# A change to a kernel

A Trainium2 kernel in raw Bass. Each change is traced through the code before it is run; then its result is given, and at the end why.

## The inputs

From the reference program:

~~~python
kernel_name = 'mk_decoder_preln_d2_seqx_r4_8694d9'
~~~

The reference program's inputs, by name, type and shape:

~~~text
x: float32 [8, 256, 256]
ctx_2048: float32 [8, 256, 512]
mask_BxS2_fk1: float32 [8, 256]
mask_BxS2_if0: int32 [8, 256]
L0_attn_Wq: float32 [256, 256]
L0_attn_Wk: float32 [256, 256]
L0_attn_Wv: float32 [256, 256]
L0_attn_Wo: float32 [256, 256]
L0_attn_bo: float32 [256]
L0_xattn_W_src: float32 [512, 512]
L0_xattn_b_src: float32 [512]
L0_xattn_W_tgt: float32 [256, 256]
L0_xattn_b_tgt: float32 [256]
L0_xattn_W_out: float32 [256, 512]
L0_xattn_b_out: float32 [256]
L0_ffn_w_router: float32 [256, 8]
L0_ffn_b_router: float32 [8]
L0_ffn_w1: float32 [8, 256, 1024]
L0_ffn_b1: float32 [8, 1024]
L0_ffn_w2: float32 [8, 1024, 256]
L0_ffn_b2: float32 [8, 256]
L1_attn_Wq: float32 [256, 256]
L1_attn_Wk: float32 [256, 256]
L1_attn_Wv: float32 [256, 256]
L1_attn_Wo: float32 [256, 256]
L1_xattn_W_in: float32 [256, 256]
L1_xattn_b_in: float32 [256]
L1_xattn_g_res: float32 [256]
L1_xattn_g_init: float32 [512]
L1_ffn_gate_w: float32 [8, 256]
L1_ffn_gate_b: float32 [8]
L1_ffn_expert_w: float32 [8, 256, 256]
L1_ffn_expert_b: float32 [8, 256]
~~~

## The kernel

This version passes the check below. Parts that the changes do not touch are left out, as marked.

~~~python
from contextlib import ExitStack
import concourse.bass as bass
from concourse import mybir
F32 = mybir.dt.float32
BF16 = mybir.dt.bfloat16
I32 = mybir.dt.int32
U32 = mybir.dt.uint32
ALU = mybir.AluOpType
ACT = mybir.ActivationFunctionType
X = mybir.AxisListType.X
P = 128
NB = 8
S = 256
TB = S // P
D = 256
DT = D // P
DC = 512
CT = DC // P
PAIRS = NB // 2
NE = 8
CAP = int(1.25 * NB * S / NE)
F = 1024
FT = F // P
XH, XD = 8, 32
# ... lines 25 to 33 left out
        self.sem, self.per = sem, per
# ... lines 35 to 38 left out
    def __init__(self, sems, per, first=0):
        self.sems, self.per, self.first = sems, per, first
# ... lines 41 to 43 left out
class OwnSignal:
    def __init__(self, sem, per):
        self.sem, self.per = sem, per
    def __call__(self, b, j=None):
        return self.sem, b[1] * self.per + (self.per if j is None else j)
class OwnHalfSignal:
    def __init__(self, sems, per):
        self.sems, self.per = sems, per
    def __call__(self, b, j=None):
        return self.sems[b[1]], self.per if j is None else j
def finish(eng, own):
    for s in own:
        for sem, count in [(s.sem, 2 * s.per)] if isinstance(s, OwnSignal) else [(x, s.per) for x in s.sems]:
            eng.wait_ge(sem, count)
            eng.sem_clear(sem)
def tile_of(b):
    i, h = b
    return i * (2 * TB) + h * TB
def decoder(nc, a):
    with ExitStack() as ctx:
        def sb(name, shape, dt=F32):
            return ctx.enter_context(nc.sbuf_tensor(name, shape, dt))
        def sem(name):
            return ctx.enter_context(nc.semaphore(name))
        g = {}
        bank = [[ctx.enter_context(nc.psum_tensor(f"bank{h}{k}", [P, 512], F32)) for k in range(4)]
                for h in range(2)]
        g["bank"] = bank
        g["x_all"] = sb("x_all", [P, NB * TB, D])
        g["depool_all"] = sb("depool_all", [P, NB * TB, D])
        g["choice_w"] = sb("choice_w", [P, NB * TB, 2])
        g["choice_row"] = sb("choice_row", [P, NB * TB, 2], U32)
        g["identf"] = sb("identf", [P, P])
        g["identb"] = sb("identb", [P, P], BF16)
# ... lines 78 to 82 left out
        g["s_l1"] = sem("layer1_constants_loaded")
        for name, per, first in (("sent", 64, 32), ("p_in", 32, 0), ("got_in", 64, 0)):
            g[name] = HalfSignal([sem(f"{name}{h}") for h in range(2)], per, first)
        g["slots"] = nc.dram_tensor("slots", (NE * CAP, D), F32, kind="Internal").ap()
        g["expert_rows"] = nc.dram_tensor("expert_rows", (NE * CAP, D), F32, kind="Internal").ap()
# ... lines 88 to 101 left out
def norm_stats(dve, x, stats, mv, var, got, b, scale_add=(1.0, LN_EPS)):
# ... lines 103 to 107 left out
        dve.bn_aggr(mv[h][:, t, :], stats[h][:, t, :]).then_inc(got["mv"].sem, 1)
    dve.wait_ge(*got["mv"](b))
    dve.tensor_scalar(var[h][:, :], mv[h][:, :, 1], *scale_add, ALU.mult, ALU.add).then_inc(got["var"].sem, 1)
def norm_apply(dve, x, xn, mv, rstd, got, b):
    h = b[1]
    dve.wait_ge(*got["rstd"](b))
    for t in range(TB):
        dve.tensor_scalar(xn[h][:, t, :], x(t), mv[h][:, t, 0:1], rstd[h][:, t:t + 1],
                          ALU.subtract, ALU.mult).then_inc(got["xn"].sem, 1)
def transpose_rows(pe, out, rows, ident, cols=DT):
    for c in range(cols):
        for t in range(TB):
            last = pe.transpose(out[:, c * S + t * P:c * S + (t + 1) * P], rows[:, t, c * P:(c + 1) * P], ident[:, :])
    return last
def layer0(nc, a, g, used):
    with ExitStack() as ctx:
        def sb(name, shape, dt=F32):
            return ctx.enter_context(nc.sbuf_tensor(name, shape, dt))
        def sb2(name, shape, dt=F32):
            return [sb(f"{name}{h}", shape, dt) for h in range(2)]
        def sem(name):
            used.append(ctx.enter_context(nc.semaphore(name)))
            return used[-1]
        def sig(name, per):
# ... lines 132 to 142 stand in the diff
        def norm_signals(name):
            return {"stats": own(name + "_stats", TB), "mv": own(name + "_mv", TB), "var": sig(name + "_var", 1),
                    "rstd": sig(name + "_rstd", 1), "xn": sig(name + "_xn", TB), "xt": sig(name + "_xt_psum", 1),
                    "xts": sig(name + "_xt", 1)}
        bank, x_all = g["bank"], g["x_all"]
        identf, identb = g["identf"], g["identb"]
        qv_w = sb("qv_w", [P, DT, 512])
        k_w = sb("k_w", [P, DT, D])
        lin_out_w = sb("lin_out_w", [P, DT, D])
        src_w = sb("src_w", [P, CT, 512])
        tgt_w = sb("tgt_w", [P, DT, D])
        out_w = sb("out_w", [P, 2 * DT, D])
        router_w = sb("router_w", [P, DT, NE])
# ... lines 156 to 160 left out
        router_b = sb("router_b", [P, NE])
        before = sb("before", [P, P])
        beforeb = sb("beforeb", [P, P], BF16)
        onesb = sb("onesb", [P, P], BF16)
        idle = sb("idle_a", [P, 6])
        mhalf = sb("mhalf", [P, TB])
        zeros = sb("zeros", [P, 1280])
        expert_ids = sb("expert_ids", [P, 4, NE])
# ... lines 169 to 174 stand in the diff
        krec, qrec = sb2("krec", [P, DT]), sb2("qrec", [P, TB])
        v_lin, kN = sb2("v_lin", [P, TB, D]), sb2("kN", [P, TB, D])
# ... lines 177 to 188 left out
        logit = sb2("logit", [P, TB, NE])
        top, topi = sb2("top", [P, TB, 8]), sb2("topi", [P, TB, 8], U32)
        topf = sb2("topf", [P, TB, 2])
        tope, tsum = sb2("tope", [P, TB, 8]), sb2("tsum", [P, TB])
        ntop = sb2("ntop", [P, TB])
        oneh = sb2("oneh", [P, TB, 2, NE])
        ohb = sb2("ohb", [P, TB, NE], BF16)
        carry = sb("carry", [P, NE])
        taken = sb2("taken", [P, TB, NE])
        posm, pos = sb2("posm", [P, TB, 2, NE]), sb2("pos", [P, TB, 2])
        keep, over = sb2("keep", [P, TB, 2]), sb2("over", [P, TB, 2])
        rowf, posc = sb2("rowf", [P, TB, 2]), sb2("posc", [P, TB, 2])
# ... lines 201 to 207 stand in the diff
        key_psum, qv_psum = sig("key_psum", 1), sig("qv_psum", TB)
        kmax_r, qmax_r = sig("kmax_r", 2), sig("qmax_r", 2)
        kexp, qexp, vlin_r = sig("kexp", DT), sig("qexp", TB), sig("vlin_r", TB)
# ... lines 211 to 213 left out
        rec_r, kvo_psum, kvo_r = own("rec_r", 3), sig("kvo_psum", 1), sig("kvo_r", DT)
        lin_psum, xb1 = sig("lin_psum", 1), sig("x_plus_lin_bias", 1)
        x1 = own("x1_ready", TB)
# ... lines 217 to 219 left out
        sc_psum, smax_r, nmax_r = turns("scores_psum", 4), own_turns("smax_r", 4), turns("nmax_r", 4)
        pexp, pT_psum, pT_a, pT_v = turns("pexp", 4 * GH), turns("probsT_psum", 4), turns("probsT_act", 4), turns("probsT_dve", 4)
# ... lines 222 to 247 stand in the diff
            (g["qkv_w"][:, :, 2 * D:3 * D], a["L1_attn_Wv"].rearrange(KT, p=P)), (g["attn_out_w"][:, :, :], a["L1_attn_Wo"].rearrange(KT, p=P)),
            (g["win_w"][:, :, :], a["L1_xattn_W_inT"].rearrange(KT, p=P)), (g["gate_w"][:, :, :], a["L1_ffn_gate_wT"].rearrange(KT, p=P)),
            (g["rope_cos"][:, :, :], a["c_cos"].rearrange("(t p) n -> p t n", p=P)),
            (g["rope_sin"][:, :, :], a["c_sin"].rearrange("(t p) n -> p t n", p=P)),
            (g["b_in"][:, :], a["L1_xattn_b_in"].partition_broadcast(P)), (g["gate_b"][:, :], a["L1_ffn_gate_b"].partition_broadcast(P)),
            (g["g_res"][:, :], a["L1_xattn_g_resC"]), (g["expert_b"][:, :, :], a["L1_ffn_expert_bC"]),
# ... lines 254 to 260 stand in the diff
        def _(sp):
            def load_src(n, h):
                sp.dma_start(src[h][:, :, :], a["ctxT"][bass.ds(n * DC, DC), :].rearrange("(c p) s -> p c s", p=P)).then_inc(src_in.sems[h], 16)
# ... lines 264 to 271 stand in the diff
                for h in range(2):
                    sp.wait_ge(*xq_r((i, h)))
                    sp.wait_ge(*xv_r((i, h)))
                    sp.wait_ge(*mb_r((i, h)))
                    load_src(i * 2 + (h + 2), h)
        @block.gpsimd
        def _(pool):
            pool.memset(zeros[:, :], 0.0).then_inc(s_zero, 1)
            pool.memset(mhalf[:, :], -0.5).then_inc(s_set, 1)
            pool.memset(onesb[:, :], 1.0).then_inc(s_set, 1)
            pool.memset(carry[:, :], 0.0).then_inc(s_set, 1)
            pool.iota(expert_ids[:, :, :], [[0, 4], [1, NE]], base=0, channel_multiplier=0,
                      allow_small_or_imprecise_dtypes=True).then_inc(s_set, 1)
            pool.wait_ge(s_zero, 1)
            for q in range(4):
# ... lines 287 to 299 stand in the diff
                    x = x_all[:, bass.ds(tile_of(b), TB), :]
                    pool.wait_ge(*N1["xn"](b))
                    pool.tensor_tensor(idle[:, 2 * 0 + b[1]:2 * 0 + b[1] + 1], mhalf[:, 0:1], mhalf[:, 0:1], ALU.add).then_inc(idle_r.sem, 1)
# ... lines 303 to 308 stand in the diff
                    pool.wait_ge(*src_in(b))
                    for t in range(TB):
                        pool.tensor_tensor(xv[h][:, t, :], vb[h][:, t, :], mask_col[h][:, t:t + 1].broadcast_to([P, D]),
                                           ALU.mult).then_inc(xv_r.sem, 1)
                for b in B:
                    x = x_all[:, bass.ds(tile_of(b), TB), :]
                    pool.wait_ge(*N2["xn"](b))
                    pool.tensor_tensor(idle[:, 2 * 1 + b[1]:2 * 1 + b[1] + 1], mhalf[:, 0:1], mhalf[:, 0:1], ALU.add).then_inc(idle_r.sem, 1)
# ... lines 317 to 354 stand in the diff
                    h = b[1]
                    act.wait_ge(*kmax_r(b))
                    for c in range(DT):
                        act.activation(kE[h][:, c, :], bank[h][1][:, c * S:(c + 1) * S], ACT.Exp, bias=kmax[h][:, c:c + 1],
                                       accum_out=ksum[h][:, c:c + 1]).then_inc(kexp.sem, 1)
                for b in B:
                    h = b[1]
                    act.wait_ge(*qmax_r(b))
                    for t in range(TB):
                        act.activation(qE[h][:, t, :], bank[h][2 + t][:, 0:D], ACT.Exp, bias=qmax[h][:, t:t + 1],
# ... lines 365 to 370 stand in the diff
                    evac(ctxT[b[1]][:, :, :].rearrange("p a c -> p (a c)"), bank[b[1]][2][:, :], [ctx_psum(b)], ctx_r.sem)
                for b in B:
                    evac(xnT[b[1]][:, :], bank[b[1]][2][:, :], [N2["xt"](b)], N2["xts"].sem)
                def exps(b, ch):
                    h = b[1]
                    act.wait_ge(*nmax_r(b, ch + 1))
                    for j in range(GH):
                        act.activation(probs[h][:, j, :], bank[h][j // 2][:, (j % 2) * S:(j % 2 + 1) * S], ACT.Exp,
                                       bias=nmax[h][:, ch, j:j + 1], scale=XD ** -0.5, accum_out=den[h][:, ch, j:j + 1]).then_inc(pexp.sems[h], 1)
# ... lines 380 to 385 left out
                for b in B:
# ... lines 387 to 405 stand in the diff
                for b in B:
                    h = b[1]
                    pe.wait_ge(*N1["xts"](b))
                    for c in range(DT):
                        for k in range(DT):
                            last = pe.matmul(bank[h][1][:, c * S:(c + 1) * S], k_w[:, k, c * P:(c + 1) * P],
                                             xnT[h][:, k * S:(k + 1) * S], start=(k == 0), stop=(k == DT - 1))
                    last.then_inc(key_psum.sem, 1)
                    for t in range(TB):
                        for k in range(DT):
# ... lines 416 to 421 stand in the diff
                    for t in range(TB):
                        for c in range(DT):
# ... lines 424 to 429 stand in the diff
                for b in B:
# ... lines 431 to 433 left out
                    for e in range(DT):
                        for t in range(TB):
# ... lines 436 to 441 stand in the diff
                    for d in range(DT):
                        for e in range(DT):
                            last = pe.matmul(bank[h][3][:, d * D:(d + 1) * D], ctxT[h][:, e, d * P:(d + 1) * P], lin_out_w[:, e, :],
# ... lines 445 to 470 left out
                    transpose_rows(pe, bank[b[1]][2], xn[b[1]], identf).then_inc(N2["xt"].sem, 1)
# ... lines 472 to 531 left out
                for b in B:
                    h = b[1]
                    pe.wait_ge(*updT_r(b))
                    for t in range(TB):
                        for k in range(2 * DT):
                            left = (xnT if k < DT else updT)[h]
                            last = pe.matmul(bank[h][1][:, t * D:(t + 1) * D], left[:, (k % DT) * S + t * P:(k % DT) * S + (t + 1) * P],
                                             out_w[:, k, :], start=(k == 0), stop=(k == 2 * DT - 1))
# ... lines 540 to 546 stand in the diff
                    for t in range(TB):
                        for k in range(DT):
# ... lines 549 to 579 stand in the diff
                    h = b[1]
# ... lines 581 to 586 stand in the diff
                    dve.tensor_copy(kN[h][:, :, :].rearrange("p t d -> p (t d)"), bank[h][1][:, :]).then_inc(kN_r.sem, 1)
                    dve.wait_ge(*qexp(b))
                    dve.reciprocal(krec[h][:, :], ksum[h][:, :]).then_inc(rec_r.sem, 1)
                    dve.reciprocal(qrec[h][:, :], qsum[h][:, :]).then_inc(rec_r.sem, 1)
                    dve.wait_ge(*rec_r(b, 2))
                    dve.tensor_scalar(qrec[h][:, :], qrec[h][:, :], 0.25 / D, None, ALU.mult).then_inc(rec_r.sem, 1)
                for b in B:
                    h = b[1]
                    dve.wait_ge(*kvo_psum(b))
                    for d in range(DT):
                        dve.tensor_scalar(kvo[h][:, d, :], bank[h][3][:, d * D:(d + 1) * D], krec[h][:, d:d + 1], None,
                                          ALU.mult).then_inc(kvo_r.sem, 1)
                for b in B:
                    h = b[1]
                    dve.wait_ge(*src_in(b))
                    dve.tensor_scalar(mask_bias[h][:, :], mask_row[h][:, :], 0.0, NEG, ALU.is_equal, ALU.mult).then_inc(mb_r.sem, 1)
                for b in B:
# ... lines 604 to 607 left out
                    for t in range(TB):
                        dve.scalar_tensor_tensor(xt(b)(t), bank[h][1][:, t * D:(t + 1) * D], qrec[h][:, t:t + 1], xt(b)(t),
                                                 ALU.mult, ALU.add).then_inc(x1.sem, 1)
                for b in B:
                    dve.wait_ge(*x1(b))
# ... lines 613 to 618 stand in the diff
                    for c in range(DT):
                        dve.scalar_tensor_tensor(xk[h][:, c, :], bank[h][0][:, c * S:(c + 1) * S], key_b[:, c:c + 1], mask_row[h][:, :],
                                                 ALU.add, ALU.mult).then_inc(xk_r.sem, 1)
                    dve.wait_ge(*xv_psum(b))
                    dve.tensor_tensor(vb[h][:, :, :], bank[h][3][:, :].rearrange("p (t d) -> p t d", t=TB),
                                      val_b[:, :].unsqueeze(1).broadcast_to([P, TB, D]), ALU.add).then_inc(vb_r.sem, 1)
                for b in B:
                    h = b[1]
                    dve.wait_ge(*xq_psum(b))
                    for c in range(DT):
                        dve.scalar_tensor_tensor(xq[h][:, c, :], bank[h][1][:, c * S:(c + 1) * S], tgt_b[:, c:c + 1], mask_row[h][:, :],
                                                 ALU.add, ALU.mult).then_inc(xq_r.sem, 1)
# ... lines 631 to 657 left out
                for b in B:
# ... lines 659 to 661 left out
                    x = x_all[:, bass.ds(tile_of(b), TB), :]
                    dve.tensor_tensor(x, bank[h][1][:, :].rearrange("p (t d) -> p t d", t=TB), x, ALU.add).then_inc(x2.sem, TB)
                for b in B:
                    dve.wait_ge(*x2(b))
# ... lines 666 to 732 stand in the diff
            return ctx.enter_context(nc.sbuf_tensor(name, shape, dt))
        def sb2(name, shape, dt=F32):
            return [sb(f"{name}{h}", shape, dt) for h in range(2)]
        def sem(name):
            used.append(ctx.enter_context(nc.semaphore(name)))
            return used[-1]
        def sig(name, per):
            return Signal(sem(name), per)
        def turns(name, per):
            return HalfSignal([sem(f"{name}{h}") for h in range(2)], per)
        bank, identf = g["bank"], g["identf"]
        w1, w2 = sb2("w1", [P, DT, F]), sb2("w2", [P, FT, D])
        b1, b2 = sb2("b1", [P, FT]), sb2("b2", [P, D])
        rows, rowsT = sb2("rows", [P, len(SLOTS), D]), sb2("rowsT", [P, DT, CAP])
# ... lines 747 to 750 left out
        g_init, mhalf = sb("g_init", [P, D]), sb("mhalf_m", [P, TB])
# ... lines 752 to 759 left out
        s_const, s_set, s_cast = sem("experts_constants_loaded"), sem("m_memsets_done"), sem("m_cast")
# ... lines 761 to 772 left out
        n_const = 16 * 3
        EDGE_J = 5
        block = ctx.enter_context(nc.Block())
        slots, expert_rows = g["slots"], g["expert_rows"]
# ... lines 777 to 838 left out
        def _(act):
            KT = "(c p) n -> p c n"
# ... lines 841 to 982 left out
def layer1(nc, a, g, used):
    with ExitStack() as ctx:
        def sb(name, shape, dt=F32):
            return ctx.enter_context(nc.sbuf_tensor(name, shape, dt))
        def sb2(name, shape, dt=F32):
            return [sb(f"{name}{h}", shape, dt) for h in range(2)]
        def sem(name):
            used.append(ctx.enter_context(nc.semaphore(name)))
            return used[-1]
        def sig(name, per):
            return Signal(sem(name), per)
        def turns(name, per):
            return HalfSignal([sem(f"{name}{h}") for h in range(2)], per)
        dve_own, early_own = [], []
        idle_r, idle_gr = OwnSignal(sem("pool_idle_b"), 1), OwnSignal(sem("pool_idle_gather"), 1)
        def own(name, per):
            dve_own.append(OwnSignal(sem(name), per))
            return dve_own[-1]
# ... lines 1001 to 1006 left out
        def norm_signals(name, own=own):
# ... lines 1008 to 1010 left out
        bank, x_all, identf, identb = g["bank"], g["x_all"], g["identf"], g["identb"]
        NG = RH // GH
# ... lines 1013 to 1016 left out
        mhalf = sb("mhalf_b", [P, TB])
        rows_i, wts = sb2("rows_i", [P, TB * 2], U32), sb2("wts", [P, TB, 2])
        got = sb2("got", [P, TB * 2, D])
        stats, mv = sb2("stats_b", [P, TB, 6]), sb2("mv_b", [P, TB, 2])
        var, rstd = sb2("var_b", [P, TB]), sb2("rstd_b", [P, TB])
        xn, xnT = sb2("xn_b", [P, TB, D]), sb2("xnT_b", [P, DT * S])
# ... lines 1023 to 1034 left out
        idle, idle_v = sb("idle", [P, 4]), sb("idle_v", [P, 2 * NG])
# ... lines 1036 to 1043 left out
        s_half, s_zero, s_set, s_const, s_cast = sem("minus_half_set"), sem("pads_zeroed"), sem("b_memsets_done"), sem("causal_loaded"), sem("causal_cast")
# ... lines 1045 to 1107 left out
            def body(i, last_turn):
                B, after = [(i, 0), (i, 1)], [(i + 1, 0), (i + 1, 1)]
                if not last_turn:
                    for b in after:
                        gather(b)
                for b in B:
                    power(var, rstd, N5["var"](b), N5["rstd"].sem, b)
                    x = x_all[:, bass.ds(tile_of(b), TB), :]
                    pool.wait_ge(*N5["xn"](b))
                    pool.tensor_tensor(idle[:, 2 + b[1]:3 + b[1]], mhalf[:, 0:1], mhalf[:, 0:1], ALU.add).then_inc(idle_r.sem, 1)
                    pool.tensor_tensor(x, x, g["depool_all"][:, bass.ds(tile_of(b), TB), :], ALU.add).then_inc(xd.sem, 1)
                for b in B:
                    power(var, rstd, N6["var"](b), N6["rstd"].sem, b)
                finish(pool, [idle_r])
                if not last_turn:
                    for b in after:
                        power(var, rstd, N4["var"](b), N4["rstd"].sem, b)
                    finish(pool, [idle_gr])
# ... lines 1126 to 1221 left out
                transpose_rows(pe, bank[b[1]][0], xn[b[1]], identf).then_inc(N4["xt"].sem, 1)
# ... lines 1223 to 1312 left out
                    transpose_rows(pe, bank[b[1]][k], xn[b[1]], identf).then_inc(N["xt"].sem, 1)
# ... lines 1314 to 1377 left out
            def xt(b):
                return lambda t: x_all[:, bass.ds(tile_of(b) + t, 1), :].rearrange("p a d -> p (a d)")
            def choices(b):
                h = b[1]
                dve.tensor_copy(rows_i[h][:, :].rearrange("p (t k) -> p t k", k=2), g["choice_row"][:, bass.ds(tile_of(b), TB), :]).then_inc(idx_r.sem, 1)
                dve.tensor_copy(wts[h][:, :, :], g["choice_w"][:, bass.ds(tile_of(b), TB), :]).then_inc(wts_r.sem, 1)
# ... lines 1384 to 1544 left out
    pos = np.arange(S, dtype=np.float32)
# ... lines 1546 to 1559 left out
    decay, first = float(np.exp(-dt)), float(np.exp(logp))
# ... lines 1561 to 1609 left out
~~~

## The check

Each version is built for the chip and then run in the instruction-level simulator with its race detector on. The run must end, and the outputs must be finite and agree with the reference within bounds. A version can fail by a data race, a semaphore race, a deadlock, NaN or inf, wrong values, a read of memory that it has not written, or a refusal by the build. The simulator fills memory that was never written with NaN and refuses most reads of bytes that still belong to an earlier tile. The race detector takes semaphore waits and drains, with what follows from them, as order. Queue order serves between TensorE's matmuls and transposes, except in the row-tile case below; on another engine it does not order a compute instruction's write after an earlier compute instruction's read, whatever the distance. It also counts as data races, when nothing orders them, two engines on one PSUM bank and 32-partition quadrant, reads included; two matmuls from different row tiles of one tiling mode into one bank and quadrant; and two Pool instructions in which different Q7 cores both read or both write the same 16 partitions, the cores being counted from each operand's start partition. A wait on an engine's compute instruction covers its earlier compute instructions. Most reads of SBUF or PSUM bytes last written under another tensor's name are refused, padding included.

## Change 1, to the kernel above

~~~diff
--- before.py
+++ after.py
@@ -132,11 +132,14 @@
             return Signal(sem(name), per)
         def turns(name, per):
             return HalfSignal([sem(f"{name}{h}") for h in range(2)], per)
-        dve_own = []
-        idle_r = OwnSignal(sem("pool_idle"), 3)
+        dve_own, late_own = [], []
+        idle_r, idle_sr = OwnSignal(sem("pool_idle"), 2), OwnSignal(sem("pool_idle_slots"), 1)
         def own(name, per):
             dve_own.append(OwnSignal(sem(name), per))
             return dve_own[-1]
+        def late(name, per):
+            late_own.append(OwnSignal(sem(name), per))
+            return late_own[-1]
         def own_turns(name, per):
             dve_own.append(OwnHalfSignal([sem(f"{name}{h}") for h in range(2)], per))
             return dve_own[-1]
@@ -169,6 +172,7 @@
         stats, mv = sb2("stats", [P, TB, 6]), sb2("mv", [P, TB, 2])
         var, rstd = sb2("var", [P, TB]), sb2("rstd", [P, TB])
         xn, xnT = sb2("xn", [P, TB, D]), sb2("xnT", [P, DT * S])
+        routed = sb2("routed", [P, TB, D])
         kE, qE = sb2("kE", [P, DT, S]), sb2("qE", [P, TB, D])
         kmax, ksum = sb2("kmax", [P, DT]), sb2("ksum", [P, DT])
         qmax, qsum = sb2("qmax", [P, TB]), sb2("qsum", [P, TB])
@@ -201,7 +205,8 @@
         slotf = sb2("slotf", [P, TB, 2])
         slot = sb2("slot", [P, 2 * TB], U32)
         wk, ws = sb2("wk", [P, TB, 2]), sb2("ws", [P, TB])
-        s_const, s_x, s_cast = sem("layer0_constants_loaded"), sem("x_loaded"), sem("constants_cast")
+        s_first, s_const, s_cast = sem("first_constants_loaded"), sem("layer0_constants_loaded"), sem("constants_cast")
+        s_x, s_rest = sem("first_x_loaded"), sem("other_x_loaded")
         s_zero, s_set = sem("zeros_set"), sem("memsets_done")
         src_in = HalfSignal([sem(f"src_loaded{h}") for h in range(2)], 48)
         N1, N2, N3 = norm_signals("n1"), norm_signals("n2"), norm_signals("n3")
@@ -222,26 +227,32 @@
         den_r, pnorm = own_turns("den_r", 4), turns("probs_normed", 4)
         updT_psum, updT_r = sig("updT_psum", 1), sig("updT_r", 1)
         xb2, xo_psum, x2 = sig("x_plus_out_bias", 1), sig("xout_psum", 1), own("x2_ready", TB)
-        lg_psum, lg_r, top_r, topi_r = sig("logit_psum", 1), own("logit_r", 1), own("top_r", TB), own("topi_r", TB)
-        topf_r, oh_r, ohb_r = own("topf_r", 2), own("oneh_r", 2 * TB), sig("ohb_r", 1)
-        cnt_psum, taken_r, carry_r = sig("count_psum", 1), own("taken_r", 1), own("carry_r", 1)
-        posm_r, pos_r, route_r = own("posm_r", 2), own("pos_r", 1), own("route_r", 8)
+        lg_psum, lg_r, top_r, topi_r = sig("logit_psum", 1), late("logit_r", 1), late("top_r", TB), late("topi_r", TB)
+        topf_r, oh_r, ohb_r = late("topf_r", 2), late("oneh_r", 2 * TB), sig("ohb_r", 1)
+        cnt_psum, taken_r, carry_r = sig("count_psum", 1), late("taken_r", 1), sig("carry_r", 1)
+        posm_r, pos_r, route_r = late("posm_r", 2), late("pos_r", 1), late("route_r", 8)
         texp, slot_r, ntop_r = sig("texp", TB), sig("slot_r", 1), sig("ntop_r", 1)
         sent = g["sent"]
-        wgt_r = own("weights_r", 5)
+        wgt_r = late("weights_r", 5)
         block = ctx.enter_context(nc.Block())
         def load(eng, out, src_ap, s, bc=False):
             eng.dma_start(out, src_ap.partition_broadcast(P) if bc else src_ap).then_inc(s, 16)
         KT = "(c p) n -> p c n"
-        const_loads = [
-            (qv_w[:, :, 0:D], a["L0_attn_Wq"].rearrange(KT, p=P)), (qv_w[:, :, D:2 * D], a["L0_attn_Wv"].rearrange(KT, p=P)),
-            (k_w[:, :, :], a["L0_attn_Wk"].rearrange(KT, p=P)), (lin_out_w[:, :, :], a["L0_attn_Wo"].rearrange(KT, p=P)),
-            (src_w[:, :, :], a["L0_xattn_W_srcT"].rearrange(KT, p=P)), (tgt_w[:, :, :], a["L0_xattn_W_tgtT"].rearrange(KT, p=P)),
-            (out_w[:, :, :], a["L0_xattn_W_outT"].rearrange(KT, p=P)), (router_w[:, :, :], a["L0_ffn_w_router"].rearrange(KT, p=P)),
+        sync_loads = [
+            (k_w[:, :, :], a["L0_attn_Wk"].rearrange(KT, p=P)), (qv_w[:, :, 0:D], a["L0_attn_Wq"].rearrange(KT, p=P)),
+            (qv_w[:, :, D:2 * D], a["L0_attn_Wv"].rearrange(KT, p=P)),
+        ]
+        first_loads = [
+            (identf[:, :], a["c_ident"]),
             (lin_b[:, :], a["L0_attn_bo"].partition_broadcast(P)), (val_b[:, :], a["L0_xattn_b_src"][D:2 * D].partition_broadcast(P)),
             (out_b[:, :], a["L0_xattn_b_out"].partition_broadcast(P)), (router_b[:, :], a["L0_ffn_b_router"].partition_broadcast(P)),
             (key_b[:, :], a["L0_xattn_b_srcC"][:, 0:DT]), (tgt_b[:, :], a["L0_xattn_b_tgtC"]),
-            (before[:, :], a["c_before"]), (identf[:, :], a["c_ident"]),
+        ]
+        const_loads = [
+            (lin_out_w[:, :, :], a["L0_attn_Wo"].rearrange(KT, p=P)),
+            (src_w[:, :, :], a["L0_xattn_W_srcT"].rearrange(KT, p=P)), (tgt_w[:, :, :], a["L0_xattn_W_tgtT"].rearrange(KT, p=P)),
+            (out_w[:, :, :], a["L0_xattn_W_outT"].rearrange(KT, p=P)), (router_w[:, :, :], a["L0_ffn_w_router"].rearrange(KT, p=P)),
+            (before[:, :], a["c_before"]),
         ]
         layer1_loads = [
             (g["qkv_w"][:, :, 0:D], a["L1_attn_Wq"].rearrange(KT, p=P)), (g["qkv_w"][:, :, D:2 * D], a["L1_attn_Wk"].rearrange(KT, p=P)),
@@ -254,7 +265,7 @@
             (g["expert_w"][:, :, :], a["L1_ffn_expert_wT"].rearrange(KT, p=P)),
         ]
         g["n_l1"] = 16 * len(layer1_loads)
-        n_const = 16 * len(const_loads)
+        n_first, n_const = 16 * len(sync_loads + first_loads), 16 * len(const_loads)
         x_tiles = a["x"].rearrange("(t p) d -> p t d", p=P)
         slots = g["slots"]
         @block.sync
@@ -264,8 +275,8 @@
                 sp.dma_start(mask_row[h][:, :], a["mask"][bass.ds(n * S, S)].partition_broadcast(P)).then_inc(src_in.sems[h], 16)
                 sp.dma_start(mask_col[h][:, :], a["maskC"][:, bass.ds(n * TB, TB)]).then_inc(src_in.sems[h], 16)
             sp.dma_start(x_all[:, 0:4, :], x_tiles[:, 0:4, :]).then_inc(s_x, 16)
-            for out, src_ap in const_loads[:8]:
-                sp.dma_start(out, src_ap).then_inc(s_const, 16)
+            for out, src_ap in sync_loads:
+                sp.dma_start(out, src_ap).then_inc(s_first, 16)
             for h in range(2):
                 load_src(h, h)
             with sp.Fori(0, PAIRS - 1) as i:
@@ -287,13 +298,25 @@
                 pool.dma_start(slots[q * 5 * P:(q + 1) * 5 * P, :].rearrange("(p r) d -> p (r d)", p=P),
                                zeros[:, :]).then_inc(sent.sems[q % 2], 16)
             pool.wait_ge(s_set, 4)
-            pool.wait_ge(s_const, n_const)
-            pool.wait_ge(s_x, 64)
+            pool.wait_ge(s_first, n_first)
+            pool.wait_ge(s_x, 16)
             def power(N, b):
                 pool.wait_ge(*N["var"](b))
                 pool.tensor_tensor(rstd[b[1]][:, :], var[b[1]][:, :], mhalf[:, :], ALU.pow).then_inc(N["rstd"].sem, 1)
-            with pool.Fori(0, PAIRS) as i:
-                B = [(i, 0), (i, 1)]
+            def to_slots(b):
+                h = b[1]
+                pool.wait_ge(*slot_r(b))
+                pool.wait_ge(sent.sems[0], sent.first)
+                pool.wait_ge(sent.sems[1], sent.first)
+                pool.tensor_tensor(idle[:, 4 + h:5 + h], mhalf[:, 0:1], mhalf[:, 0:1], ALU.add).then_inc(idle_sr.sem, 1)
+                for t in range(TB):
+                    for k in range(2):
+                        pool.indirect_dma_start(
+                            out=slots, out_offset=bass.IndirectOffsetOnAxis(ap=slot[h][:, 2 * t + k:2 * t + k + 1], axis=0),
+                            in_=routed[h][:, t, :], in_offset=None, bounds_check=NE * CAP - 1, oob_is_err=False,
+                        ).then_inc(sent.sems[h], 16)
+            def body(i, first_turn):
+                B, last = [(i, 0), (i, 1)], [(i - 1, 0), (i - 1, 1)]
                 for b in B:
                     power(N1, b)
                 for b in B:
@@ -303,6 +326,10 @@
                     pool.tensor_tensor(x, x, lin_b[:, :].unsqueeze(1).broadcast_to([P, TB, D]), ALU.add).then_inc(xb1.sem, 1)
                 for b in B:
                     power(N2, b)
+                if not first_turn:
+                    for b in last:
+                        to_slots(b)
+                    finish(pool, [idle_sr])
                 for b in B:
                     h = b[1]
                     pool.wait_ge(*vb_r(b))
@@ -317,38 +344,35 @@
                     pool.tensor_tensor(x, x, out_b[:, :].unsqueeze(1).broadcast_to([P, TB, D]), ALU.add).then_inc(xb2.sem, 1)
                 for b in B:
                     power(N3, b)
-                for b in B:
-                    h = b[1]
-                    pool.wait_ge(*slot_r(b))
-                    pool.wait_ge(sent.sems[0], sent.first)
-                    pool.wait_ge(sent.sems[1], sent.first)
-                    pool.tensor_tensor(idle[:, 2 * 2 + b[1]:2 * 2 + b[1] + 1], mhalf[:, 0:1], mhalf[:, 0:1], ALU.add).then_inc(idle_r.sem, 1)
-                    for t in range(TB):
-                        for k in range(2):
-                            pool.indirect_dma_start(
-                                out=slots, out_offset=bass.IndirectOffsetOnAxis(ap=slot[h][:, 2 * t + k:2 * t + k + 1], axis=0),
-                                in_=xn[h][:, t, :], in_offset=None, bounds_check=NE * CAP - 1, oob_is_err=False,
-                            ).then_inc(sent.sems[h], 16)
                 finish(pool, [idle_r])
+            body(0, True)
+            pool.wait_ge(s_rest, 48)
+            with pool.Fori(1, PAIRS) as i:
+                body(i, False)
+            for h in range(2):
+                to_slots((PAIRS - 1, h))
             for h in range(2):
                 pool.wait_ge(*sent((PAIRS - 1, h)))
         @block.scalar
         def _(act):
+            for out, src_ap in first_loads:
+                act.dma_start(out, src_ap).then_inc(s_first, 16)
+            for out, src_ap in const_loads:
+                act.dma_start(out, src_ap).then_inc(s_const, 16)
             for q in range(1, 4):
-                act.dma_start(x_all[:, 4 * q:4 * q + 4, :], x_tiles[:, 4 * q:4 * q + 4, :]).then_inc(s_x, 16)
-            for out, src_ap in const_loads[8:]:
-                act.dma_start(out, src_ap).then_inc(s_const, 16)
-            act.wait_ge(s_const, n_const)
-            act.activation(identb[:, :], identf[:, :], ACT.Copy).then_inc(s_cast, 1)
-            act.activation(beforeb[:, :], before[:, :], ACT.Copy).then_inc(s_cast, 1)
-            for out, src_ap in layer1_loads:
-                act.dma_start(out, src_ap).then_inc(g["s_l1"], 16)
+                act.dma_start(x_all[:, 4 * q:4 * q + 4, :], x_tiles[:, 4 * q:4 * q + 4, :]).then_inc(s_rest, 16)
             def evac(out, psum, waits, done):
                 for w in waits:
                     act.wait_ge(*w)
                 act.activation(out, psum, ACT.Copy).then_inc(done, 1)
-            with act.Fori(0, PAIRS) as i:
-                B = [(i, 0), (i, 1)]
+            def top_exps(b):
+                h = b[1]
+                act.wait_ge(*ntop_r(b))
+                for t in range(TB):
+                    act.activation(tope[h][:, t, :], top[h][:, t, :], ACT.Exp, bias=ntop[h][:, t:t + 1],
+                                   accum_out=tsum[h][:, t:t + 1]).then_inc(texp.sem, 1)
+            def body(i, first_turn):
+                B, last = [(i, 0), (i, 1)], [(i - 1, 0), (i - 1, 1)]
                 for b in B:
                     evac(xnT[b[1]][:, :], bank[b[1]][0][:, :], [N1["xt"](b)], N1["xts"].sem)
                 for b in B:
@@ -365,6 +389,9 @@
                                        accum_out=qsum[h][:, t:t + 1]).then_inc(qexp.sem, 1)
                     for t in range(TB):
                         act.activation(v_lin[h][:, t, :], bank[h][2 + t][:, D:2 * D], ACT.Copy).then_inc(vlin_r.sem, 1)
+                if not first_turn:
+                    for b in last:
+                        top_exps(b)
                 for b in B:
                     evac(qT[b[1]][:, :], bank[b[1]][0][:, :], [qT_psum(b)], qT_r.sem)
                 for b in B:
@@ -387,19 +414,32 @@
                     evac(updT[b[1]][:, :], bank[b[1]][2][:, :], [updT_psum(b)], updT_r.sem)
                 for b in B:
                     evac(xnT[b[1]][:, :], bank[b[1]][0][:, :], [N3["xt"](b)], N3["xts"].sem)
-                for b in B:
-                    h = b[1]
-                    act.wait_ge(*ntop_r(b))
-                    for t in range(TB):
-                        act.activation(tope[h][:, t, :], top[h][:, t, :], ACT.Exp, bias=ntop[h][:, t:t + 1],
-                                       accum_out=tsum[h][:, t:t + 1]).then_inc(texp.sem, 1)
+            body(0, True)
+            act.wait_ge(s_first, n_first)
+            act.wait_ge(s_const, n_const)
+            act.activation(identb[:, :], identf[:, :], ACT.Copy).then_inc(s_cast, 1)
+            act.activation(beforeb[:, :], before[:, :], ACT.Copy).then_inc(s_cast, 1)
+            for out, src_ap in layer1_loads:
+                act.dma_start(out, src_ap).then_inc(g["s_l1"], 16)
+            with act.Fori(1, PAIRS) as i:
+                body(i, False)
+            for h in range(2):
+                top_exps((PAIRS - 1, h))
         @block.tensor
         def _(pe):
-            pe.wait_ge(s_const, n_const)
-            pe.wait_ge(s_cast, 2)
+            pe.wait_ge(s_first, n_first)
             pe.wait_ge(s_set, 4)
-            with pe.Fori(0, PAIRS) as i:
-                B = [(i, 0), (i, 1)]
+            def counts(b):
+                h = b[1]
+                o = bank[h][0]
+                pe.wait_ge(*ohb_r(b))
+                pe.matmul(o[:, 0:NE], beforeb[:, :], ohb[h][:, 0, :], start=True, stop=True)
+                pe.matmul(o[:, NE:2 * NE], onesb[:, :], ohb[h][:, 0, :], start=True, stop=False)
+                pe.matmul(o[:, NE:2 * NE], beforeb[:, :], ohb[h][:, 1, :], start=False, stop=True)
+                pe.matmul(o[:, 2 * NE:3 * NE], onesb[:, :], ohb[h][:, 0, :], start=True, stop=False)
+                pe.matmul(o[:, 2 * NE:3 * NE], onesb[:, :], ohb[h][:, 1, :], start=False, stop=True).then_inc(cnt_psum.sem, 1)
+            def body(i, first_turn):
+                B, last_pair = [(i, 0), (i, 1)], [(i - 1, 0), (i - 1, 1)]
                 for b in B:
                     pe.wait_ge(*N1["xn"](b))
                     transpose_rows(pe, bank[b[1]][0], xn[b[1]], identf).then_inc(N1["xt"].sem, 1)
@@ -416,6 +456,9 @@
                             last = pe.matmul(bank[h][2 + t][:, :], xnT[h][:, k * S + t * P:k * S + (t + 1) * P],
                                              qv_w[:, k, :], start=(k == 0), stop=(k == DT - 1))
                         last.then_inc(qv_psum.sem, 1)
+                if not first_turn:
+                    for b in last_pair:
+                        counts(b)
                 for b in B:
                     h = b[1]
                     pe.wait_ge(*kexp(b))
@@ -424,6 +467,9 @@
                             last = pe.transpose(bank[h][1][:, t * D + c * P:t * D + (c + 1) * P],
                                                 kE[h][:, c, t * P:(t + 1) * P], identf[:, :])
                     last.then_inc(kN_psum.sem, 1)
+                if not first_turn:
+                    for b in last_pair:
+                        pe.wait_ge(*carry_r(b))
                 for b in B:
                     pe.wait_ge(*qexp(b))
                     transpose_rows(pe, bank[b[1]][0], qE[b[1]], identf).then_inc(qT_psum.sem, 1)
@@ -436,6 +482,8 @@
                             last = pe.matmul(bank[h][2][:, e * D:(e + 1) * D], v_lin[h][:, t, e * P:(e + 1) * P], kN[h][:, t, :],
                                              start=(t == 0), stop=(t == TB - 1))
                     last.then_inc(ctx_psum.sem, 1)
+                if first_turn:
+                    pe.wait_ge(s_const, n_const)
                 for b in B:
                     h = b[1]
                     pe.wait_ge(*ctx_r(b))
@@ -540,7 +588,7 @@
                     last.then_inc(xo_psum.sem, 1)
                 for b in B:
                     pe.wait_ge(*N3["xn"](b))
-                    transpose_rows(pe, bank[b[1]][0], xn[b[1]], identf).then_inc(N3["xt"].sem, 1)
+                    transpose_rows(pe, bank[b[1]][0], routed[b[1]], identf).then_inc(N3["xt"].sem, 1)
                 for b in B:
                     h = b[1]
                     pe.wait_ge(*N3["xts"](b))
@@ -549,31 +597,95 @@
                             last = pe.matmul(bank[h][2][:, t * NE:(t + 1) * NE], xnT[h][:, k * S + t * P:k * S + (t + 1) * P],
                                              router_w[:, k, :], start=(k == 0), stop=(k == DT - 1))
                     last.then_inc(lg_psum.sem, 1)
-                for b in B:
-                    h = b[1]
-                    o = bank[h][3]
-                    pe.wait_ge(*ohb_r(b))
-                    pe.matmul(o[:, 0:NE], beforeb[:, :], ohb[h][:, 0, :], start=True, stop=True)
-                    pe.matmul(o[:, NE:2 * NE], onesb[:, :], ohb[h][:, 0, :], start=True, stop=False)
-                    pe.matmul(o[:, NE:2 * NE], beforeb[:, :], ohb[h][:, 1, :], start=False, stop=True)
-                    pe.matmul(o[:, 2 * NE:3 * NE], onesb[:, :], ohb[h][:, 0, :], start=True, stop=False)
-                    pe.matmul(o[:, 2 * NE:3 * NE], onesb[:, :], ohb[h][:, 1, :], start=False, stop=True).then_inc(cnt_psum.sem, 1)
+            body(0, True)
+            pe.wait_ge(s_cast, 2)
+            with pe.Fori(1, PAIRS) as i:
+                body(i, False)
+            for h in range(2):
+                counts((PAIRS - 1, h))
         @block.vector
         def _(dve):
-            dve.wait_ge(s_x, 64)
-            dve.wait_ge(s_const, n_const)
+            dve.wait_ge(s_x, 16)
+            dve.wait_ge(s_first, n_first)
             dve.wait_ge(s_set, 4)
-            with dve.Fori(0, PAIRS) as i:
-                B = [(i, 0), (i, 1)]
-                def xt(b):
-                    return lambda t: x_all[:, bass.ds(tile_of(b) + t, 1), :].rearrange("p a d -> p (a d)")
+            def xt(b):
+                return lambda t: x_all[:, bass.ds(tile_of(b) + t, 1), :].rearrange("p a d -> p (a d)")
+            def logits(b):
+                h = b[1]
+                dve.wait_ge(*lg_psum(b))
+                dve.tensor_tensor(logit[h][:, :, :], bank[h][2][:, 0:TB * NE].rearrange("p (t e) -> p t e", t=TB),
+                                  router_b[:, :].unsqueeze(1).broadcast_to([P, TB, NE]), ALU.add).then_inc(lg_r.sem, 1)
+            def choose(b):
+                h = b[1]
+                dve.wait_ge(*lg_r(b))
+                for t in range(TB):
+                    dve.max(top[h][:, t, :], logit[h][:, t, :]).then_inc(top_r.sem, 1)
+                dve.wait_ge(*top_r(b))
+                for t in range(TB):
+                    dve.max_index(topi[h][:, t, :], top[h][:, t, :], logit[h][:, t, :]).then_inc(topi_r.sem, 1)
+                dve.tensor_scalar(ntop[h][:, :], top[h][:, :, 0], -1.0, None, ALU.mult).then_inc(ntop_r.sem, 1)
+                dve.wait_ge(*topi_r(b))
+                dve.tensor_copy(topf[h][:, :, :], topi[h][:, :, 0:2]).then_inc(topf_r.sem, 2)
+                dve.wait_ge(*topf_r(b))
+                for t in range(TB):
+                    for k in range(2):
+                        dve.tensor_scalar(oneh[h][:, t, k, :], expert_ids[:, 0, :], topf[h][:, t, k:k + 1], None,
+                                          ALU.is_equal).then_inc(oh_r.sem, 1)
+                dve.wait_ge(*oh_r(b))
+                dve.tensor_tensor(ohb[h][:, :, :], oneh[h][:, :, 0, :], oneh[h][:, :, 1, :], ALU.add).then_inc(ohb_r.sem, 1)
+            def slots_taken(b):
+                h = b[1]
+                dve.wait_ge(*cnt_psum(b))
+                dve.tensor_tensor(taken[h][:, :, :], bank[h][3][:, 0:TB * NE].rearrange("p (t e) -> p t e", t=TB),
+                                  carry[:, :].unsqueeze(1).broadcast_to([P, TB, NE]), ALU.add).then_inc(taken_r.sem, 1)
+                dve.wait_ge(*taken_r(b))
+                dve.tensor_tensor(carry[:, :], carry[:, :], bank[h][3][:, 2 * NE:3 * NE], ALU.add).then_inc(carry_r.sem, 1)
+            def places(b):
+                h = b[1]
+                for t in range(TB):
+                    dve.tensor_tensor(posm[h][:, t, :, :], oneh[h][:, t, :, :], taken[h][:, t, :].unsqueeze(1).broadcast_to([P, 2, NE]),
+                                      ALU.mult).then_inc(posm_r.sem, 1)
+                dve.wait_ge(*posm_r(b))
+                dve.tensor_reduce(pos[h][:, :, :], posm[h][:, :, :, :], X, ALU.add).then_inc(pos_r.sem, 1)
+                dve.wait_ge(*pos_r(b))
+                dve.wait_ge(*carry_r(b))
+                dve.tensor_scalar(keep[h][:, :, :], pos[h][:, :, :], float(CAP), None, ALU.is_lt).then_inc(route_r.sem, 1)
+                dve.tensor_scalar(over[h][:, :, :], pos[h][:, :, :], float(CAP), 4.0 * NE * CAP, ALU.is_ge, ALU.mult).then_inc(route_r.sem, 1)
+                dve.tensor_scalar(posc[h][:, :, :], pos[h][:, :, :], float(CAP - 1), None, ALU.min).then_inc(route_r.sem, 1)
+                dve.wait_ge(*route_r(b, 3))
+                dve.scalar_tensor_tensor(rowf[h][:, :, :], topf[h][:, :, :], float(CAP), posc[h][:, :, :], ALU.mult, ALU.add).then_inc(route_r.sem, 1)
+                dve.wait_ge(*route_r(b, 4))
+                dve.tensor_tensor(slotf[h][:, :, :], rowf[h][:, :, :], over[h][:, :, :], ALU.add).then_inc(route_r.sem, 1)
+                dve.wait_ge(*route_r(b, 5))
+                dve.tensor_copy(slot[h][:, :], slotf[h][:, :, :].rearrange("p t k -> p (t k)")).then_inc(slot_r.sem, 1)
+                dve.tensor_copy(g["choice_row"][:, bass.ds(tile_of(b), TB), :], rowf[h][:, :, :]).then_inc(route_r.sem, 1)
+                dve.wait_ge(*texp(b))
+                dve.reciprocal(ws[h][:, :], tsum[h][:, :]).then_inc(wgt_r.sem, 1)
+                dve.tensor_tensor(wk[h][:, :, :], tope[h][:, :, 0:2], keep[h][:, :, :], ALU.mult).then_inc(wgt_r.sem, 1)
+                dve.wait_ge(*wgt_r(b, 2))
+                dve.tensor_tensor(wk[h][:, :, :], wk[h][:, :, :], ws[h][:, :].unsqueeze(2).broadcast_to([P, TB, 2]), ALU.mult).then_inc(wgt_r.sem, 1)
+                dve.wait_ge(*wgt_r(b, 3))
+                dve.tensor_reduce(ws[h][:, :], wk[h][:, :, :], X, ALU.add).then_inc(wgt_r.sem, 1)
+                dve.wait_ge(*wgt_r(b, 4))
+                dve.tensor_scalar(ws[h][:, :], ws[h][:, :], 1e-6, None, ALU.max).then_inc(wgt_r.sem, 1)
+                dve.wait_ge(*wgt_r(b, 5))
+                dve.reciprocal(ws[h][:, :], ws[h][:, :]).then_inc(route_r.sem, 1)
+                dve.wait_ge(*route_r(b, 7))
+                dve.tensor_tensor(g["choice_w"][:, bass.ds(tile_of(b), TB), :], wk[h][:, :, :],
+                                  ws[h][:, :].unsqueeze(2).broadcast_to([P, TB, 2]), ALU.mult).then_inc(route_r.sem, 1)
+            def body(i, first_turn):
+                B, last_pair = [(i, 0), (i, 1)], [(i - 1, 0), (i - 1, 1)]
                 for b in B:
                     norm_stats(dve, xt(b), stats, mv, var, N1, b)
-                for b in B:
-                    dve.wait_ge(*sent(b, 0))
+                if not first_turn:
+                    for b in last_pair:
+                        logits(b)
+                for b in B:
                     norm_apply(dve, xt(b), xn, mv, rstd, N1, b)
                 for b in B:
                     h = b[1]
+                    if not first_turn:
+                        choose(last_pair[h])
                     dve.wait_ge(*key_psum(b))
                     dve.tensor_reduce(kmax[h][:, :], bank[h][1][:, :].rearrange("p (c s) -> p c s", c=DT), X, ALU.max, negate=True).then_inc(kmax_r.sem, 2)
                 for b in B:
@@ -581,6 +693,9 @@
                     for t in range(TB):
                         dve.wait_ge(*qv_psum(b, t + 1))
                         dve.tensor_reduce(qmax[h][:, t:t + 1], bank[h][2 + t][:, 0:D], X, ALU.max, negate=True).then_inc(qmax_r.sem, 1)
+                if not first_turn:
+                    for b in last_pair:
+                        slots_taken(b)
                 for b in B:
                     h = b[1]
                     dve.wait_ge(*kN_psum(b))
@@ -613,6 +728,9 @@
                     norm_stats(dve, xt(b), stats, mv, var, N2, b)
                 for b in B:
                     norm_apply(dve, xt(b), xn, mv, rstd, N2, b)
+                if not first_turn:
+                    for b in last_pair:
+                        places(b)
                 for b in B:
                     h = b[1]
                     dve.wait_ge(*xk_psum(b))
@@ -666,67 +784,19 @@
                     norm_stats(dve, xt(b), stats, mv, var, N3, b)
                 for b in B:
                     h = b[1]
-                    norm_apply(dve, xt(b), xn, mv, rstd, N3, b)
-                for b in B:
-                    h = b[1]
-                    dve.wait_ge(*lg_psum(b))
-                    dve.tensor_tensor(logit[h][:, :, :], bank[h][2][:, 0:TB * NE].rearrange("p (t e) -> p t e", t=TB),
-                                      router_b[:, :].unsqueeze(1).broadcast_to([P, TB, NE]), ALU.add).then_inc(lg_r.sem, 1)
-                    dve.wait_ge(*lg_r(b))
-                    for t in range(TB):
-                        dve.max(top[h][:, t, :], logit[h][:, t, :]).then_inc(top_r.sem, 1)
-                    dve.wait_ge(*top_r(b))
-                    for t in range(TB):
-                        dve.max_index(topi[h][:, t, :], top[h][:, t, :], logit[h][:, t, :]).then_inc(topi_r.sem, 1)
-                    dve.tensor_scalar(ntop[h][:, :], top[h][:, :, 0], -1.0, None, ALU.mult).then_inc(ntop_r.sem, 1)
-                    dve.wait_ge(*topi_r(b))
-                    dve.tensor_copy(topf[h][:, :, :], topi[h][:, :, 0:2]).then_inc(topf_r.sem, 2)
-                    dve.wait_ge(*topf_r(b))
-                    for t in range(TB):
-                        for k in range(2):
-                            dve.tensor_scalar(oneh[h][:, t, k, :], expert_ids[:, 0, :], topf[h][:, t, k:k + 1], None,
-                                              ALU.is_equal).then_inc(oh_r.sem, 1)
-                    dve.wait_ge(*oh_r(b))
-                    dve.tensor_tensor(ohb[h][:, :, :], oneh[h][:, :, 0, :], oneh[h][:, :, 1, :], ALU.add).then_inc(ohb_r.sem, 1)
-                for b in B:
-                    h = b[1]
-                    dve.wait_ge(*cnt_psum(b))
-                    dve.tensor_tensor(taken[h][:, :, :], bank[h][3][:, 0:TB * NE].rearrange("p (t e) -> p t e", t=TB),
-                                      carry[:, :].unsqueeze(1).broadcast_to([P, TB, NE]), ALU.add).then_inc(taken_r.sem, 1)
-                    dve.wait_ge(*taken_r(b))
-                    dve.tensor_tensor(carry[:, :], carry[:, :], bank[h][3][:, 2 * NE:3 * NE], ALU.add).then_inc(carry_r.sem, 1)
-                    for t in range(TB):
-                        dve.tensor_tensor(posm[h][:, t, :, :], oneh[h][:, t, :, :], taken[h][:, t, :].unsqueeze(1).broadcast_to([P, 2, NE]),
-                                          ALU.mult).then_inc(posm_r.sem, 1)
-                    dve.wait_ge(*posm_r(b))
-                    dve.tensor_reduce(pos[h][:, :, :], posm[h][:, :, :, :], X, ALU.add).then_inc(pos_r.sem, 1)
-                    dve.wait_ge(*pos_r(b))
-                    dve.wait_ge(*carry_r(b))
-                    dve.tensor_scalar(keep[h][:, :, :], pos[h][:, :, :], float(CAP), None, ALU.is_lt).then_inc(route_r.sem, 1)
-                    dve.tensor_scalar(over[h][:, :, :], pos[h][:, :, :], float(CAP), 4.0 * NE * CAP, ALU.is_ge, ALU.mult).then_inc(route_r.sem, 1)
-                    dve.tensor_scalar(posc[h][:, :, :], pos[h][:, :, :], float(CAP - 1), None, ALU.min).then_inc(route_r.sem, 1)
-                    dve.wait_ge(*route_r(b, 3))
-                    dve.scalar_tensor_tensor(rowf[h][:, :, :], topf[h][:, :, :], float(CAP), posc[h][:, :, :], ALU.mult, ALU.add).then_inc(route_r.sem, 1)
-                    dve.wait_ge(*route_r(b, 4))
-                    dve.tensor_tensor(slotf[h][:, :, :], rowf[h][:, :, :], over[h][:, :, :], ALU.add).then_inc(route_r.sem, 1)
-                    dve.wait_ge(*route_r(b, 5))
-                    dve.tensor_copy(slot[h][:, :], slotf[h][:, :, :].rearrange("p t k -> p (t k)")).then_inc(slot_r.sem, 1)
-                    dve.tensor_copy(g["choice_row"][:, bass.ds(tile_of(b), TB), :], rowf[h][:, :, :]).then_inc(route_r.sem, 1)
-                    dve.wait_ge(*texp(b))
-                    dve.reciprocal(ws[h][:, :], tsum[h][:, :]).then_inc(wgt_r.sem, 1)
-                    dve.tensor_tensor(wk[h][:, :, :], tope[h][:, :, 0:2], keep[h][:, :, :], ALU.mult).then_inc(wgt_r.sem, 1)
-                    dve.wait_ge(*wgt_r(b, 2))
-                    dve.tensor_tensor(wk[h][:, :, :], wk[h][:, :, :], ws[h][:, :].unsqueeze(2).broadcast_to([P, TB, 2]), ALU.mult).then_inc(wgt_r.sem, 1)
-                    dve.wait_ge(*wgt_r(b, 3))
-                    dve.tensor_reduce(ws[h][:, :], wk[h][:, :, :], X, ALU.add).then_inc(wgt_r.sem, 1)
-                    dve.wait_ge(*wgt_r(b, 4))
-                    dve.tensor_scalar(ws[h][:, :], ws[h][:, :], 1e-6, None, ALU.max).then_inc(wgt_r.sem, 1)
-                    dve.wait_ge(*wgt_r(b, 5))
-                    dve.reciprocal(ws[h][:, :], ws[h][:, :]).then_inc(route_r.sem, 1)
-                    dve.wait_ge(*route_r(b, 7))
-                    dve.tensor_tensor(g["choice_w"][:, bass.ds(tile_of(b), TB), :], wk[h][:, :, :],
-                                      ws[h][:, :].unsqueeze(2).broadcast_to([P, TB, 2]), ALU.mult).then_inc(route_r.sem, 1)
+                    dve.wait_ge(*sent(b, 0))
+                    norm_apply(dve, xt(b), routed, mv, rstd, N3, b)
                 finish(dve, dve_own)
+                if not first_turn:
+                    finish(dve, late_own)
+            body(0, True)
+            dve.wait_ge(s_rest, 48)
+            with dve.Fori(1, PAIRS) as i:
+                body(i, False)
+            last_pair = [(PAIRS - 1, 0), (PAIRS - 1, 1)]
+            for step in (logits, choose, slots_taken, places):
+                for b in last_pair:
+                    step(b)
 def experts(nc, a, g, used):
     with ExitStack() as ctx:
         def sb(name, shape, dt=F32):
~~~

### Trace

1. Hunks in order.
- Semaphores: `idle_r` goes from 3 to 2 per half, `idle_sr` and `late_own` are new.
- Buffers: `routed` x2, each [128, 2, 256] F32, 2 KiB per partition.
- Load semaphores: `s_first`, `s_rest` added, `s_x` narrowed. The routing signals move to `late`, `carry_r` becomes a `sig`.
- Load lists split; SP issues three weight loads on `s_first`.
- Pool: scatter moved to `to_slots`, reading `routed`, one turn late; turn 0 peeled.
- ACT: `top_exps` one turn late, casts after turn 0.
- PE: `counts` one turn late, `o = bank[h][0]`; wait on `carry_r`; N3 transposes `routed`.
- DVE: routing split into `logits`, `choose`, `slots_taken`, `places`, one turn late.

2. Load counts. `n_first` = 16 * (3 + 7) = 160, from three SP loads and seven ACT loads. `n_const` = 16 * 6 = 96, all from ACT. `s_x` gets 16 for tiles 0 to 3, which is exactly `tile_of` for pair 0 plus four. `s_rest` gets 48, and both Pool and DVE wait for 48 before turn 1. The counts match. PE uses `lin_out_w`, `src_w` and later weights after `pe.wait_ge(s_const, n_const)` in turn 0. `beforeb` is used only by `counts`, after `s_cast` 2. Any use of `identb` inside layer 0's omitted lines is not printed.

3. Does the delayed logits read survive the next turn's use of bank 2? PE writes bank[h][2] with q/v after waiting `N1["xts"]`, which follows `N1["xt"]`, which follows `N1["xn"]`. DVE issues `logits` for both halves before `norm_apply` of N1, and a wait on an engine's compute instruction covers its earlier compute instructions. The overwrite is ordered behind the read.

4. Is `xn` safe to reuse for N1 with the scatter still pending? The scatter's source is now `routed[h]`. The next write to it follows `dve.wait_ge(*sent(b, 0))`. Zeroing gives each `sent` half 2 * 16 = 32, and each pair adds 4 * 16 = 64. The constructor has per 64, first 32, so turn 1 is expected to want 96, reached by pair 0's scatter in Pool's turn 1. That scatter depends on `slot_r` from `places`, which DVE issues before N3 of turn 1. No cycle there. Pool also serves N2's power before `to_slots`, and `places` sits after N2's apply, so Pool does not starve DVE.

5. Deadlock among PE, DVE and ACT in turn 1? DVE runs `choose` for half 0, then waits `key_psum`; PE produces keys and q/v for both halves without needing `ohb_r`, then runs `counts`. `choose` for half 1 needs only logits. DVE then does kmax, qmax, and `slots_taken` on `cnt_psum`. ACT reaches `top_exps` after qexp. PE waits `carry_r` after the kN transposes, and DVE can supply it because `slots_taken` precedes its kN wait. All waits can be met.

6. `late_own` clearing: DVE in turn 1 adds 2 * per to each, e.g. `route_r` 16: per half three, one, one, one for choice_row, one reciprocal, one choice_w = 8. `wgt_r` per half: 1+1+1+1+1 = 5. `finish(dve, late_own)` waits for 2 * per and clears; in turn 0 it is skipped and no increments occurred. Only DVE waits on these. `carry_r` is no longer cleared and carries a growing count, which suits its PE waiter.

7. Which bank do the counts travel through? Writer: `o = bank[h][0]`, with five matmuls into columns 0 to 23, the last incrementing `cnt_psum`. Reader: `dve.tensor_tensor(taken[h]..., bank[h][3][:, 0:TB * NE]...)` and `carry + bank[h][3][:, 2 * NE:3 * NE]`. These are different banks. PE's `carry_r` wait before the qT transposes into `bank[b[1]][0]` guards bank 0, while DVE reads bank 3.

8. What is in bank[h][3] then? In turn 1, PE wrote `bank[h][2 + t]` for t = 1: columns 0 to 255 are q, 256 to 511 are v. DVE has waited `qv_psum`, so the bytes are finite q projections of pair 1. `taken` and `carry` would become projection values instead of counts. That alone spoils `pos`, the slots and `choice_row`.

9. Who else touches bank[h][3] at that time? ACT, after `qmax_r(b)`, runs `act.activation(qE[h][:, t, :], bank[h][2 + t][:, 0:D], ACT.Exp...)` and the v_lin copy from `bank[h][2 + t][:, D:2 * D]`. DVE, having issued qmax, goes straight to `slots_taken` with only `cnt_psum` waited. `counts` on PE waits `ohb_r`, not `qexp` or `vlin_r`; DVE waits `qexp` only later, in the kN block. Nothing orders ACT's reads of bank[0][3] and DVE's reads of the same bank on the same partitions. The Trainium skill's PSUM page says two engines on one bank and quadrant collide even when both only read. This pair is unordered in every looped turn.

10. A second place: `for b in last_pair: slots_taken(b)`. Half 0 ends with the write of `carry`, increment on `carry_r`. Half 1 waits `cnt_psum` for (i-1, 1), then reads `carry`. The old block had `dve.wait_ge(*carry_r(b))` inside each half before the next began; it now sits in `places`, after both halves. PE's `counts` for half 1 does not depend on `carry_r` of half 0. Half 1's wait `taken_r` for half 1 comes after its read. The skill's VectorE page says the DRAIN does not make a same-engine read-after-write safe. The write and read of `carry` are also unordered, including in the tail after the loop.

11. Operands: `routed` as indirect DMA source and transpose input is SBUF F32, written by `norm_apply` before either read, with `xn` signalled. Legal. Growth is 4 KiB; the total cannot be formed from the printed lines.

12. Weighing: the wrong bank gives wrong values at the final comparison, but the race detector meets the unordered bank 3 accesses in turn 1, and the `carry` read beside them, before any output is compared. The forecast is a data race, with wrong values behind it.

Verdict before the run: it fails with a data race (chance of passing: 2 in 100).

### Result

The version failed with a data race.

~~~text
PsumBankConflict: PSUM bank conflict (core 0): DVE READ(bank03) and the earlier Activation READ(bank03) both use PSUM bank 3, partitions 0-31, and nothing orders them: the earlier instruction is Activation instruction #105 and engine DVE is only synchronized with Activation instructions through #97.
Prior Instruction I-480 : ACT Activation out=[dt.float32@v_lin0_set+256:[[512, 128], [1, 256]]] in=[dt.float32@bank03_set+256:[[512, 128], [1, 256]], 0, 1, 0] func=ActivationFunctionType.Copy  update:S[vlin_r]++1
Current Instruction I-1883 : DVE TensorTensor wait:S[count_psum]>=R[DVE_tmp_1816] out=[dt.float32@taken0_set:[[16, 128], [1, 16]]] in=[dt.float32@bank03_set:[[512, 128], [1, 16]], dt.float32@carry_set:[[8, 128], [0, 2], [1, 8]]] op=AluOpType.add  update:S[taken_r]++1
~~~

## Trying a fix

Steps 7 and 9 found this: instruction #105, the v_lin copy, and the taken add both read bank03 because slots_taken kept bank[h][3] while counts writes bank[h][0]. The reader must follow. Step 10's carry read needs a carry_r wait between halves.

~~~diff
--- before.py
+++ after.py
@@ -637,8 +637,9 @@
                 h = b[1]
                 dve.wait_ge(*cnt_psum(b))
-                dve.tensor_tensor(taken[h][:, :, :], bank[h][3][:, 0:TB * NE].rearrange("p (t e) -> p t e", t=TB),
+                dve.tensor_tensor(taken[h][:, :, :], bank[h][0][:, 0:TB * NE].rearrange("p (t e) -> p t e", t=TB),
                                   carry[:, :].unsqueeze(1).broadcast_to([P, TB, NE]), ALU.add).then_inc(taken_r.sem, 1)
                 dve.wait_ge(*taken_r(b))
-                dve.tensor_tensor(carry[:, :], carry[:, :], bank[h][3][:, 2 * NE:3 * NE], ALU.add).then_inc(carry_r.sem, 1)
+                dve.tensor_tensor(carry[:, :], carry[:, :], bank[h][0][:, 2 * NE:3 * NE], ALU.add).then_inc(carry_r.sem, 1)
+                dve.wait_ge(*carry_r(b))
             def places(b):
                 h = b[1]
~~~

Bank 0 is free for counts: PE has waited N1's xts, DVE reads after cnt_psum, and the qT transposes wait for both carry_r counts. The added wait orders half 0's carry write before half 1's read, in the loop and in the tail, and depends only on DVE's own add, so it cannot deadlock. No space is added. Left-out lines and later turns, which the first fault hid, are the remaining risk. Chance of passing: 88 in 100.

The patched version passed the check.

The run confirms the patch on every simulated turn and the tail; the patched version was not run on a chip. It cures the fault: the counts now reach their reader through bank 0, and the late routing, the split loads and `routed` all stay. The new wait holds DVE until the `carry` add completes, and the older `carry_r` wait in `places` is now redundant. The wait was not tested apart from the bank lines.

## Why change 1 failed

The deciding rule, in the message and on the Trainium skill's PSUM page, is that two engines on one bank and quadrant collide, reads included, unless something orders them.

Before the change the count matmuls wrote bank 3 at the turn's end, and DVE read it after `cnt_psum`, so writer and reader agreed. On a chip the failing version may collide in bank 3, and even without a collision `taken` and `carry` take q projections in the looped turns (not run).

The trace in hindsight. Steps 7 and 9 decided it, and the message names the `v_lin` pair on half 0. Recounted: `n_first` 160, `n_const` 96, `sent` 96, `route_r` 8 and `wgt_r` 5 per half all hold. Step 4's `sent` target leaned on the left-out body of `HalfSignal`. The patched version settles the doubt on loads, deadlock and clears in steps 2 to 6 for the simulator. Step 10's second fault, half 1 reading `carry` with no wait on half 0's write, is absent from the patched version, which waits `carry_r` inside `slots_taken`. No run shows it failing alone.

To carry over. When a producer is moved to another PSUM bank, check that each reader names the new bank. When a per-half block is split into stages, check that shared state such as `carry` is still ordered between one half's write and the other half's read.
